# A change to a kernel

A Trainium2 kernel in raw Bass. Each change is traced through the code before it is run; then its result is given, and at the end why.

## The inputs

From the reference program:

~~~python
kernel_name = 'mk_decoder_postln_d1_seqx_r8_4365b9'
~~~

The reference program's inputs, by name, type and shape:

~~~text
x: float32 [8, 128, 128]
ctx_1024: float32 [8, 77, 128]
L0_attn_w_qkv: float32 [128, 3072]
L0_attn_w_conv: float32 [16, 1, 13, 1]
L0_attn_w_fc: float32 [1024, 128]
L0_attn_b_fc: float32 [128]
L0_ffn_gate_w: float32 [128, 8]
L0_ffn_w1: float32 [8, 128, 512]
L0_ffn_b1: float32 [8, 512]
L0_ffn_w2: float32 [8, 512, 128]
L0_ffn_b2: float32 [8, 128]
~~~

## The kernel

This version passes the check below. Parts that the changes do not touch are left out, as marked.

~~~python
from contextlib import ExitStack
import concourse.bass as bass
from concourse import mybir
F32 = mybir.dt.float32
U32 = mybir.dt.uint32
ALU = mybir.AluOpType
ACT = mybir.ActivationFunctionType
AX_X = mybir.AxisListType.X
P = 128
B, N, D = 8, 128, 128
H, DH = 16, 64
M = 32
L = N // M
ITERS = 6
K = 13
S = 77
E, F = 8, 512
FK = F // P
PAIRS = H // 2
HG = H // 4
GROUPS = B * HG
CH = 4
GC = GROUPS // CH
NB = B * N // P + E - 1
EPS = 1e-5
BANK = 512
def cubic_factors():
    r = 4.0
    for _ in range(60):
        r -= (((r - 7) * r + 15) * r - 13) / ((3 * r - 14) * r + 15)
    return r, r - 7, 13 / r
ROOT, QB, QA = cubic_factors()
def program(nc, x, ctx_in, w_qkv, w_conv, w_fc, b_fc, gate_w, w1, b1, w2, b2, out):
    ctx = ExitStack()
    with ctx:
        def sb(name, shape, dtype=F32):
            return ctx.enter_context(nc.sbuf_tensor(name, shape, dtype))
        def sem(name):
            return ctx.enter_context(nc.semaphore(name))
        bank = [ctx.enter_context(nc.psum_tensor(f"bank{i}", [P, BANK], F32)) for i in range(8)]
        ident = sb("ident", [P, P])
        eye_a = sb("eye_a", [P, M])
        ones = sb("ones", [1, P])
# ... lines 44 to 47 left out
        WT = sb("WT", [P, 3, PAIRS, D])
        wfc = sb("wfc", [P, PAIRS, D])
        NV = sb("NV", [P, H, D])
        qkl = sb("qkl", [P, PAIRS, 2, B * M])
        GG = sb("GG", [P, B, 2, H, M])
        A1 = sb("A1", [P, B, H, M])
        E3 = sb("E3", [P, B, HG, N])
        E3T = sb("E3T", [P, 2, BANK])
        YT = sb("YT", [P, 2, BANK])
        A2 = sb("A2", [P, GROUPS, M])
        A2T = sb("A2T", [P, GROUPS, M])
        V = sb("V", [P, GROUPS, 2, M])
        MM = sb("MM", [P, GROUPS, 2, M])
        GB = sb("GB", [P, GROUPS, M])
        Tt = sb("Tt", [P, H, N])
        taps = sb("taps", [H, K])
        tapr = sb("tapr", [H, 2 * P - 1])
        ctxn = sb("ctxn", [S, B, D])
        ctxT = sb("ctxT", [P, B, S])
# ... lines 67 to 70 left out
        b1n = sb("b1n", [E * FK, P])
        b1T = sb("b1T", [P, E * FK])
# ... lines 73 to 75 left out
        before = sb("before", [P, P])
# ... lines 77 to 84 left out
        CC = gg_flat[:, 0:4096].rearrange("p (b h m) -> p b h m", b=B, h=H)
        U = gg_flat[:, 4096:8192].rearrange("p (b g d) -> p b g d", b=B, g=HG)
        CT = A1[:].rearrange("p b h m -> p (b h m)").rearrange("p (b g n) -> p b g n", b=B, g=HG)
        xTr = GB[:].rearrange("p g m -> p (g m)").rearrange("p (b n) -> p b n", b=B)
        R = E3
# ... lines 90 to 106 left out
        Pd = qkl[:].rearrange("p a w c -> p (a w c)").rearrange("p (g c) -> p g c", g=GROUPS)
        Qd = WT[:].rearrange("p w a d -> p (w a d)").rearrange("p (s g c) -> p s g c", s=3, g=GC)
        in_x, in_wq, in_wk, in_wv = sem("in_x"), sem("in_wq"), sem("in_wk"), sem("in_wv")
        in_wfc, in_ctx, in_taps, in_bfc = sem("in_wfc"), sem("in_ctx"), sem("in_taps"), sem("in_bfc")
        in_ffn, in_b1, taps_out, in_T = sem("in_ffn"), sem("in_b1"), sem("taps_out"), sem("in_T")
        out_done = sem("out_done")
        zero_done, ident_ready, const_ready = sem("zero_done"), sem("ident_ready"), sem("const_ready")
        taps_zero, taps_rev, taps_ready, xb_ready = (sem("taps_zero"), sem("taps_rev"), sem("taps_ready"),
                                                     sem("xb_ready"))
        ve, ac = sem("vector_step"), sem("scalar_step")
# ... lines 117 to 122 left out
        GG_mm, GG_even, GG_odd = sem("GG_mm"), sem("GG_even"), sem("GG_odd")
        peak_ready, peak_mm, cinv_ready, c_mm, c_ready = (sem("peak_ready"), sem("peak_mm"), sem("cinv_ready"),
                                                          sem("c_mm"), sem("c_ready"))
        P0_mm, P0_ready = sem("P0_mm"), sem("P0_ready")
        ctxT_mm, ctxT_ready, b1T_mm, b1T_ready = sem("ctxT_mm"), sem("ctxT_ready"), sem("b1T_mm"), sem("b1T_ready")
        NV_mm, NV_ready = sem("NV_mm"), sem("NV_ready")
        sim1_mm, sim1_shift, exp1_done, rsum1, A1_ready = (sem("sim1_mm"), sem("sim1_shift"), sem("exp1_done"),
                                                           sem("rsum1"), sem("A1_ready"))
        sim3_mm, max3_ready, exp3_done, rsum3, attn3_ready = (sem("sim3_mm"), sem("max3_ready"), sem("exp3_done"),
                                                              sem("rsum3"), sem("attn3_ready"))
        E3T_mm, E3T_ready, YT_mm, YT_ready = sem("E3T_mm"), sem("E3T_ready"), sem("YT_mm"), sem("YT_ready")
        R_mm, R_ready = sem("R_mm"), sem("R_ready")
        C_mm, C_even, C_odd = sem("C_mm"), sem("C_even"), sem("C_odd")
        CT_mm, CT_even, CT_odd = sem("CT_mm"), sem("CT_even"), sem("CT_odd")
        PV_mm, MQ_ready, QM_mm, V_ready = sem("PV_mm"), sem("MQ_ready"), sem("QM_mm"), sem("V_ready")
        U_mm, U_even, U_odd = sem("U_mm"), sem("U_even"), sem("U_odd")
        Pd_zero, Qd_zero = sem("Pd_zero"), sem("Qd_zero")
# ... lines 140 to 156 left out
        padded = nc.dram_tensor("padded_taps", (H, 2 * P - 1), F32)
        xs_dram = nc.dram_tensor("sorted_tokens", (NB * P, D), F32)
        ys_dram = nc.dram_tensor("sorted_outputs", (NB * P, D), F32)
# ... lines 160 to 170 left out
        def stat(name, lo=0, n=None):
            a, k = cols[name]
            return st[:, a + lo:a + lo + (k if n is None else n)]
        steps = ITERS * CH
        def v_count(k):
            return 5 * (k + 1) if k < steps - CH else 5 * (steps - CH) + 4 * (k + 1 - (steps - CH))
        def slot_rows(t):
            return t.ap().rearrange("(j p) d -> p j d", p=P)
        def quad(q):
            return slice(M * q, M * (q + 1))
# ... lines 181 to 214 left out
        def _(pool):
# ... lines 216 to 240 left out
            nc.gpsimd.tensor_scalar(tapr[:, P - 1:P], tapr[:, P - 1:P], 1.0, None, ALU.add).then_inc(taps_ready, 1)
            pool.wait_ge(ident_ready, 1)
            for q in range(4):
                eye = ident[quad(q), quad(q)]
                nc.gpsimd.tensor_scalar(eye_a[quad(q), :], eye, QA, None, ALU.mult).then_inc(const_ready, 1)
            pool.wait_ge(const_ready, 1 + E + 4)
            pool.wait_ge(xT_ready, 2)
            nc.gpsimd.tensor_copy(xTr, xT[:].rearrange("p (b n) -> p b n", b=B)[:, :, ::-1]).then_inc(xTr_ready, 1)
            pool.wait_ge(in_bfc, 16)
            nc.gpsimd.tensor_tensor(xb[:], x_sb[:], bfc[:].unsqueeze(1).broadcast_to([P, B, D]), ALU.add
                                    ).then_inc(xb_ready, 1)
            pool.wait_ge(GG_mm, H)
            nc.gpsimd.memset(Pd, 0.0).then_inc(Pd_zero, 1)
            pool.wait_ge(NV_mm, 2)
            nc.gpsimd.memset(Qd, 0.0).then_inc(Qd_zero, 1)
            for b in range(B):
                pool.wait_ge(rsum3, b + 1)
                nc.gpsimd.tensor_tensor(E3[:, b], E3[:, b], stat("r3", HG * b, HG).unsqueeze(2)
                                        .broadcast_to([P, HG, N]), ALU.mult).then_inc(attn3_ready, 1)
                pool.wait_ge(rsum1, b + 1)
                nc.gpsimd.tensor_tensor(A1[:, b], A1[:, b], stat("rs1", H * b, H).unsqueeze(2)
                                        .broadcast_to([P, H, M]), ALU.mult).then_inc(A1_ready, 1)
            pool.wait_ge(QM_mm, steps)
            nc.gpsimd.memset(xs, 0.0).then_inc(xs_zero, 1)
            pool.wait_ge(x2_ready, B)
            pool.wait_ge(xs_cleared, 16)
            pool.wait_ge(slot_ready, 1)
            for b in range(B):
                nc.gpsimd.indirect_dma_start(out=xs_dram.ap(), out_offset=bass.IndirectOffsetOnAxis(slot_u[:, b:b + 1], 0),
                                             in_=x2[:, b, :], in_offset=None).then_inc(xs_sent, 16)
            pool.wait_ge(ys_sent, 16 * NB)
            for b in range(B):
                nc.gpsimd.indirect_dma_start(out=yg[:, b, :], out_offset=None, in_=ys_dram.ap(),
# ... lines 274 to 276 left out
        def _(pe):
# ... lines 278 to 309 left out
            for h in range(H):
                if h < 2:
                    pe.wait_ge(sim2_shift, h + 1)
                if h >= 8:
                    pe.wait_ge(GG_even if h % 2 == 0 else GG_odd, (h - 8) // 2 + 1)
                k = slice(DH * (h % 2), DH * (h % 2) + DH)
                mm(bank[(2 + h) % 8][:, 0:256], WT[k, 0, h // 2, :], qkl[k, h // 2, 1, :], start=True, stop=True)
                mm(bank[(2 + h) % 8][:, 256:512], WT[k, 1, h // 2, :], qkl[k, h // 2, 0, :],
                   start=True, stop=True).then_inc(GG_mm, 1)
            pe.wait_ge(in_wfc, 16)
            pe.wait_ge(GG_odd, 7)
            pe.wait_ge(GG_even, 8)
            for p in range(PAIRS):
                for w in range(2):
                    k = slice(DH * w, DH * w + DH)
                    c = P * (p % 4)
                    i = mm(bank[(5 + p // 4 + 2 * w) % 8][:, c:c + P], WT[k, 2, p, :], wfc[k, p, :],
                           start=True, stop=True)
                if p % 4 == 3:
                    i.then_inc(NV_mm, 1)
            pe.wait_ge(in_ctx, 16)
            pe.wait_ge(GG_odd, 8)
            pe.wait_ge(in_b1, 16)
            for b in range(B):
                i = tr(bank[1][:, S * (b % 4):S * (b % 4) + S], ctxn[:, b, :], ident[0:S, 0:S])
                if b == 3:
                    i.then_inc(ctxT_mm, 1)
                    pe.wait_ge(ctxT_ready, 1)
            i.then_inc(ctxT_mm, 1)
            pe.wait_ge(ctxT_ready, 2)
            tr(bank[1][:, 0:E * FK], b1n[:], ident[0:E * FK, 0:E * FK]).then_inc(b1T_mm, 1)
            pe.wait_ge(peak_ready, 1)
            for w in range(2):
                i = tr(bank[2][0:1, P * w:P * w + P], stat("peak", w, 1), ident[:])
            i.then_inc(peak_mm, 1)
            pe.wait_ge(const_ready, 1)
            pe.wait_ge(cinv_ready, 1)
            mm(bank[2][:, 256:257], ones[:], stat("cinv")[0:1, :], start=True, stop=True).then_inc(c_mm, 1)
            pe.wait_ge(A2T_ready, 1)
            for g in range(GROUPS):
                for q in range(4):
                    t = A2T[quad(q), g, :]
                    i = mm(bank[3 + g // 16][quad(q), M * (g % 16):M * (g % 16) + M], t, t, start=True, stop=True)
                if g % 16 == 15:
                    i.then_inc(P0_mm, 1)
            pe.wait_ge(b1T_ready, 1)
            pe.wait_ge(c_ready, 1)
            pe.wait_ge(NV_ready, 2)
            pe.wait_ge(P0_ready, 12)
            pe.wait_ge(xTr_ready, 1)
            for s in range(B + 5):
                if s < B:
                    if s >= 2:
                        pe.wait_ge(sim1_shift, s - 1)
                    mm(bank[1 + s % 2][:], xTr[:, s, :], GG[:, s, 0].rearrange("p h m -> p (h m)"),
                       start=True, stop=True).then_inc(sim1_mm, 1)
                    if s >= 2:
                        pe.wait_ge(exp3_done, HG * (s - 1))
                    for g in range(HG):
                        i = mm(bank[5 + s % 2][:, N * g:N * g + N], GG[:, s, 1, 4 * g:4 * g + 4].rearrange("p h m -> p (h m)"),
                               xT[:, N * s:N * s + N], start=True, stop=True)
                    i.then_inc(sim3_mm, 1)
                if 3 <= s < B + 3:
                    b = s - 3
                    pe.wait_ge(attn3_ready, b + 1)
                    if b >= 1:
# ... lines 376 to 379 left out
                if 4 <= s < B + 4:
                    b = s - 4
                    pe.wait_ge(E3T_ready, b + 1)
                    if b >= 1:
                        pe.wait_ge(YT_ready, b)
                    mm(bank[0][:], x_sb[:, b, :], E3T[:, b % 2, :], start=True, stop=True).then_inc(YT_mm, 1)
                if s >= 5:
                    b = s - 5
                    pe.wait_ge(YT_ready, b + 1)
                    if b >= 2:
                        pe.wait_ge(R_ready, b - 1)
                    for h in range(H):
                        i = mm(bank[3 + b % 2][quad(h % 4), P * (h // 4):P * (h // 4) + P],
                               YT[:, b % 2, M * h:M * h + M], NV[:, h, :], start=True, stop=True)
                    i.then_inc(R_mm, 1)
            pe.wait_ge(A1_ready, B)
            pe.wait_ge(in_T, 16)
            pe.wait_ge(R_ready, B)
            for p in range(PAIRS):
                for w in range(2):
                    i = mm(bank[p][:, 256 * w:256 * w + 256], Tt[:, 2 * p + w, :], A1[:, :, 2 * p + w, :],
                           start=True, stop=True)
                i.then_inc(C_mm, 1)
            pe.wait_ge(C_even, 4)
            pe.wait_ge(C_odd, 4)
            for b in range(B):
                for g in range(HG):
                    i = tr(bank[b][:, N * g:N * g + N], CC[:, b, 4 * g:4 * g + 4].rearrange("p h m -> p (h m)"), ident[:])
                i.then_inc(CT_mm, 1)
            pe.wait_ge(CT_even, 4)
            pe.wait_ge(CT_odd, 4)
            pe.wait_ge(const_ready, 1 + E + 4)
            for k in range(steps + 2):
                if k < steps:
                    c = k % CH
                    if k >= CH:
                        pe.wait_ge(V_ready, 5 * (k - CH + 1))
                    if k >= 2:
                        pe.wait_ge(MQ_ready, 5 * (k - 1))
# ... lines 419 to 422 left out
                if k >= 2:
# ... lines 424 to 426 left out
                    if j >= 2:
                        pe.wait_ge(V_ready, v_count(j - 2))
                    for g in range(GC):
                        i = mm(bank[2 + c % 2][:, 64 * g + M * last:64 * g + 64], Qd[:, j % 3, g, :],
                               MM[:, GC * c + g, 1 if last else 0:2, :], start=True, stop=True)
                    i.then_inc(QM_mm, 1)
            for b in range(B):
                if b % 2 == 0:
                    pe.wait_ge(V_ready, v_count(steps - CH + b // 2))
                if b >= 4:
                    pe.wait_ge(U_even if b % 2 == 0 else U_odd, (b - 4) // 2 + 1)
                for g in range(HG):
                    i = mm(bank[4 + b % 4][:, D * g:D * g + D], Pd[:, HG * b + g, :], R[:, b, g, :],
                           start=True, stop=True)
                i.then_inc(U_mm, 1)
            for b in range(B):
                pe.wait_ge(U_even if b % 2 == 0 else U_odd, b // 2 + 1)
                for g in range(HG):
                    i = mm(bank[b // 4][:, D * (b % 4):D * (b % 4) + D], CT[:, b, g, :], U[:, b, g, :],
                           start=(g == 0), stop=(g == HG - 1))
                if b % 4 == 3:
                    i.then_inc(attn_mm, 1)
# ... lines 449 to 529 left out
        def _(act):
# ... lines 531 to 534 left out
            for n in range(6):
                act.wait_ge(WT_mm, n + 1)
                nc.scalar.copy(WT[:, n // 2, 4 * (n % 2):4 * (n % 2) + 4, :],
                               bank[(4 + n) % 8][:].rearrange("p (a d) -> p a d", a=4)).then_inc(WT_ready, 1)
                if n in (1, 3):
                    i = n // 2
                    act.wait_ge(sim2_shift, i + 1)
                    nc.scalar.activation(A2[:, 16 * i:16 * i + 16], A2[:, 16 * i:16 * i + 16], ACT.Exp,
                                         scale=DH ** -0.5 / L / L).then_inc(sim2_exp, 1)
            for h in range(0, H, 2):
                act.wait_ge(GG_mm, h + 1)
                nc.scalar.copy(GG[:, :, :, h, :].rearrange("p b w m -> p w b m"),
                bank[(2 + h) % 8][:].rearrange("p (w b m) -> p w b m", w=2, b=B)).then_inc(GG_even, 1)
            for n in range(2):
                act.wait_ge(NV_mm, n + 1)
                for w in range(2):
                    i = nc.scalar.copy(NV[:, 8 * n + w:8 * n + 8:2, :],
                                       bank[(5 + n + 2 * w) % 8][:].rearrange("p (a d) -> p a d", a=4))
                    i.then_inc(NV_ready if w else ac, 1)
            for n in range(2):
                act.wait_ge(ctxT_mm, n + 1)
                nc.scalar.copy(ctxT[:, 4 * n:4 * n + 4, :], bank[1][:, 0:4 * S].rearrange("p (a s) -> p a s", a=4)
                               ).then_inc(ctxT_ready, 1)
            act.wait_ge(b1T_mm, 1)
            nc.scalar.copy(b1T[:], bank[1][:, 0:E * FK]).then_inc(b1T_ready, 1)
            act.wait_ge(c_ready, 1)
            for n in range(2):
                act.wait_ge(P0_mm, n + 1)
                nc.scalar.activation(V[:, 16 * n:16 * n + 16, 0, :], bank[3 + n][:].rearrange("p (g m) -> p g m", g=16),
                                     ACT.Copy, scale=stat("c")).then_inc(P0_ready, 1)
                for q in range(4):
                    if n == 0 and q == 0:
                        act.wait_ge(Pd_zero, 1)
                    nc.scalar.activation(Pd[quad(q), 16 * n:16 * n + 16, quad(q)],
                                         bank[3 + n][quad(q), :].rearrange("p (g m) -> p g m", g=16),
                                         ACT.Copy, scale=stat("c")[quad(q), :]).then_inc(P0_ready, 1)
                nc.scalar.activation(V[:, 16 * n:16 * n + 16, 1, :], A2[:, 16 * n:16 * n + 16], ACT.Copy,
                                     scale=stat("c")).then_inc(P0_ready, 1)
            for s in range(B + 5):
                if s < B:
                    act.wait_ge(sim1_shift, s + 1)
                    nc.scalar.activation(A1[:, s], A1[:, s], ACT.Exp, scale=DH ** -0.5 / L).then_inc(exp1_done, 1)
                    act.wait_ge(max3_ready, s + 1)
                    for g in range(HG):
                        nc.scalar.activation(E3[:, s, g, :], bank[5 + s % 2][:, N * g:N * g + N], ACT.Exp,
                                             bias=stat("nm3", HG * s + g, 1), scale=DH ** -0.5 / L,
                                             accum_out=stat("s3", HG * s + g, 1)).then_inc(exp3_done, 1)
                if 4 <= s < B + 4:
                    act.wait_ge(YT_mm, s - 3)
                    nc.scalar.copy(YT[:, (s - 4) % 2, :], bank[0][:]).then_inc(YT_ready, 1)
                if s >= 5:
                    b = s - 5
                    act.wait_ge(R_mm, b + 1)
                    nc.scalar.copy(R[:, b], bank[3 + b % 2][:].rearrange("p (g d) -> p g d", g=HG)).then_inc(R_ready, 1)
            for p in range(1, PAIRS, 2):
                act.wait_ge(C_mm, p + 1)
                nc.scalar.copy(CC[:, :, 2 * p:2 * p + 2].rearrange("p b h m -> p h b m"), bank[p][:].rearrange("p (h b m) -> p h b m", h=2, b=B)
                               ).then_inc(C_odd, 1)
            for b in range(1, B, 2):
                act.wait_ge(CT_mm, b + 1)
                nc.scalar.copy(CT[:, b], bank[b][:].rearrange("p (g n) -> p g n", g=HG)).then_inc(CT_odd, 1)
            for k in range(steps):
                c, last = k % CH, k >= steps - CH
                act.wait_ge(QM_mm, k + 1)
                if not last:
                    nc.scalar.mul(V[:, GC * c:GC * c + GC],
                                  bank[2 + c % 2][:].rearrange("p (g w m) -> p g w m", g=GC, w=2),
                                  0.25).then_inc(V_ready, 1)
                for q in range(4):
                    ps = bank[2 + c % 2][quad(q), :].rearrange("p (g w m) -> p g w m", g=GC, w=2)
                    nc.scalar.mul(Pd[quad(q), GC * c:GC * c + GC, quad(q)], ps[:, :, 1 if last else 0, :],
                                  0.25).then_inc(V_ready, 1)
            for b in range(1, B, 2):
                act.wait_ge(U_mm, b + 1)
                nc.scalar.copy(U[:, b], bank[4 + b % 4][:].rearrange("p (g d) -> p g d", g=HG)).then_inc(U_odd, 1)
            act.wait_ge(var_ready, 1)
            nc.scalar.activation(stat("sd"), stat("sd"), ACT.Sqrt).then_inc(std_ready, 1)
            for n in range(2):
                act.wait_ge(cs_mm, n + 1)
                nc.scalar.activation(gx[:, 4 * n:4 * n + 4, :], bank[2 + n][0:S, :].rearrange("p (b n) -> p b n", b=4),
                                     ACT.Gelu_apprx_tanh).then_inc(gx_ready, 1)
            act.wait_ge(var_ready, 2)
            nc.scalar.activation(stat("sd"), stat("sd"), ACT.Sqrt).then_inc(std_ready, 1)
            act.wait_ge(gate_shift, 1)
            nc.scalar.activation(stat("gp"), stat("gp"), ACT.Exp).then_inc(gate_exp, 1)
            act.wait_ge(expert_ready, 1)
            experts = [act.value_load(expert_u[0:1, j:j + 1], min_val=0, max_val=E - 1) for j in range(NB)]
            for j in range(NB):
# ... lines 623 to 631 left out
        def _(dve):
            v = nc.vector
            count = [0]
            def step(ins):
                ins.then_inc(ve, 1)
                count[0] += 1
            def settle():
                dve.wait_ge(ve, count[0])
# ... lines 640 to 670 left out
            step(v.tensor_reduce(stat("peak", 0, 1), stat("cs"), AX_X, ALU.max))
            v.tensor_reduce(stat("peak", 1, 1), stat("rows"), AX_X, ALU.max).then_inc(peak_ready, 1)
            for h in range(1, H, 2):
                dve.wait_ge(GG_mm, h + 1)
                v.tensor_copy(GG[:, :, :, h, :].rearrange("p b w m -> p w b m"),
                bank[(2 + h) % 8][:].rearrange("p (w b m) -> p w b m", w=2, b=B)).then_inc(GG_odd, 1)
            dve.wait_ge(peak_mm, 1)
            step(v.tensor_reduce(stat("pk")[0:1, :], bank[2][0:1, 0:256].rearrange("p (w n) -> p w n", w=2),
                                 AX_X, ALU.max))
            settle()
            step(v.tensor_tensor(stat("prod")[0:1, :], stat("pk", 0, 1)[0:1, :], stat("pk", 1, 1)[0:1, :], ALU.mult))
            settle()
            v.reciprocal(stat("cinv")[0:1, :], stat("prod")[0:1, :]).then_inc(cinv_ready, 1)
            dve.wait_ge(c_mm, 1)
            v.tensor_copy(stat("c"), bank[2][:, 256:257]).then_inc(c_ready, 1)
            for s in range(B + 3):
                if s < B:
                    ps = bank[1 + s % 2][:].rearrange("p (h m) -> p h m", h=H)
# ... lines 689 to 694 left out
                    v.tensor_tensor(A1[:, s], ps, stat("mx1", H * s, H).unsqueeze(2).broadcast_to([P, H, M]),
                                    ALU.subtract).then_inc(sim1_shift, 1)
                    v.tensor_scalar(stat("nm3", HG * s, HG), stat("nm3", HG * s, HG), -DH ** -0.5 / L, None,
                                    ALU.mult).then_inc(max3_ready, 1)
# ... lines 699 to 704 left out
                if 1 <= s < B + 1:
                    b = s - 1
                    dve.wait_ge(exp3_done, HG * (b + 1))
                    v.reciprocal(stat("r3", HG * b, HG), stat("s3", HG * b, HG)).then_inc(rsum3, 1)
                    dve.wait_ge(exp1_done, b + 1)
                    step(v.tensor_reduce(stat("rs1", H * b, H), A1[:, b], AX_X, ALU.add))
                    settle()
                    v.reciprocal(stat("rs1", H * b, H), stat("rs1", H * b, H)).then_inc(rsum1, 1)
            for p in range(0, PAIRS, 2):
                dve.wait_ge(C_mm, p + 1)
                v.tensor_copy(CC[:, :, 2 * p:2 * p + 2].rearrange("p b h m -> p h b m"), bank[p][:].rearrange("p (h b m) -> p h b m", h=2, b=B)
                              ).then_inc(C_even, 1)
            for b in range(0, B, 2):
                dve.wait_ge(CT_mm, b + 1)
                v.tensor_copy(CT[:, b], bank[b][:].rearrange("p (g n) -> p g n", g=HG)).then_inc(CT_even, 1)
            dve.wait_ge(Qd_zero, 1)
            dve.wait_ge(const_ready, 1 + E + 4)
            for k in range(steps):
                c = k % CH
                g = slice(GC * c, GC * c + GC)
                if k >= CH:
                    dve.wait_ge(V_ready, 5 * (k - CH) + 1)
                else:
                    dve.wait_ge(P0_ready, 6 * (c // 2 + 1))
                step(v.scalar_tensor_tensor(out=GB[:, g], in0=V[:, g, 0, :], scalar=QB,
                                            in1=eye_a[:].unsqueeze(1).broadcast_to([P, GC, M]),
                                            op0=ALU.mult, op1=ALU.add))
                dve.wait_ge(PV_mm, k + 1)
                ps = bank[c % 2][:].rearrange("p (g w m) -> p g w m", g=GC, w=2)
                v.scalar_tensor_tensor(out=MM[:, g].rearrange("p g w m -> p (g w m)"),
                                       in0=V[:, g].rearrange("p g w m -> p (g w m)"), scalar=ROOT,
                                       in1=bank[c % 2][:], op0=ALU.mult, op1=ALU.subtract).then_inc(MQ_ready, 1)
                settle()
                if k >= 3:
                    dve.wait_ge(QM_mm, k - 2)
                for q in range(4):
                    v.tensor_tensor(Qd[quad(q), k % 3, :, quad(q)], GB[quad(q), g], ps[quad(q), :, 0, :], ALU.add
                                    ).then_inc(MQ_ready, 1)
            for b in range(0, B, 2):
                dve.wait_ge(U_mm, b + 1)
                v.tensor_copy(U[:, b], bank[4 + b % 4][:].rearrange("p (g d) -> p g d", g=HG)).then_inc(U_even, 1)
            def layer_norm(n, src, dst, ready):
                settle()
                for b in range(B):
                    step(v.bn_stats(stat("bn", 6 * b, 6), src[:, b, :]))
                settle()
                for b in range(B):
                    step(v.bn_aggr(stat("mv", 2 * b, 2), stat("bn", 6 * b, 6)))
                settle()
                v.tensor_scalar(stat("sd"), stat("mv").rearrange("p (b w) -> p b w", w=2)[:, :, 1], EPS, None,
                                ALU.add).then_inc(var_ready, 1)
                dve.wait_ge(std_ready, n + 1)
                step(v.reciprocal(stat("rstd"), stat("sd")))
                settle()
                for b in range(B):
                    v.tensor_scalar(dst[:, b, :], src[:, b, :], stat("mv", 2 * b, 1), stat("rstd", b, 1),
                                    ALU.subtract, ALU.mult).then_inc(ready, 1)
            dve.wait_ge(xb_ready, 1)
            for n in range(2):
                dve.wait_ge(attn_mm, n + 1)
                step(v.tensor_tensor(y[:, 4 * n:4 * n + 4, :], xb[:, 4 * n:4 * n + 4, :],
                                     bank[n][:].rearrange("p (b d) -> p b d", b=4), ALU.add))
            layer_norm(0, y, x1, x1_ready)
            for n in range(2):
                dve.wait_ge(x1T_mm, n + 1)
# ... lines 770 to 868 left out
INS = ["x", "ctx_1024", "L0_attn_w_qkv", "L0_attn_w_conv", "L0_attn_w_fc", "L0_attn_b_fc", "L0_ffn_gate_w",
       "L0_ffn_w1", "L0_ffn_b1", "L0_ffn_w2", "L0_ffn_b2"]
def kernel(**inputs):
# ... lines 872 to 876 left out
    for name in INS:
        a = np.ascontiguousarray(inputs[name])
        arrays["in_" + name] = a
        args.append(nc.dram_tensor("in_" + name, a.shape, mybir.dt.from_np(a.dtype), kind="ExternalInput").ap())
    args.append(nc.dram_tensor("out_x", (B, N, D), F32, kind="ExternalOutput").ap())
# ... lines 882 to 885 left out
~~~

## The check

Each version is built for the chip and then run in the instruction-level simulator with its race detector on. The run must end, and the outputs must be finite and agree with the reference within bounds. A version can fail by a data race, a semaphore race, a deadlock, NaN or inf, wrong values, a read of memory that it has not written, or a refusal by the build. The simulator fills memory that was never written with NaN and refuses most reads of bytes that still belong to an earlier tile.

## Change 1, to the kernel above

~~~diff
--- before.py
+++ after.py
@@ -123,7 +123,7 @@
         GG_mm, GG_even, GG_odd = sem("GG_mm"), sem("GG_even"), sem("GG_odd")
         peak_ready, peak_mm, cinv_ready, c_mm, c_ready = (sem("peak_ready"), sem("peak_mm"), sem("cinv_ready"),
                                                           sem("c_mm"), sem("c_ready"))
-        P0_mm, P0_ready = sem("P0_mm"), sem("P0_ready")
+        P0_mm, P0_ready, W0_ready = sem("P0_mm"), sem("P0_ready"), sem("W0_ready")
         ctxT_mm, ctxT_ready, b1T_mm, b1T_ready = sem("ctxT_mm"), sem("ctxT_ready"), sem("b1T_mm"), sem("b1T_ready")
         NV_mm, NV_ready = sem("NV_mm"), sem("NV_ready")
         sim1_mm, sim1_shift, exp1_done, rsum1, A1_ready = (sem("sim1_mm"), sem("sim1_shift"), sem("exp1_done"),
@@ -251,8 +251,10 @@
                                     ).then_inc(xb_ready, 1)
             pool.wait_ge(GG_mm, H)
             nc.gpsimd.memset(Pd, 0.0).then_inc(Pd_zero, 1)
-            pool.wait_ge(NV_mm, 2)
-            nc.gpsimd.memset(Qd, 0.0).then_inc(Qd_zero, 1)
+            pool.wait_ge(c_ready, 1)
+            for n in range(2):
+                nc.gpsimd.tensor_scalar(V[:, 16 * n:16 * n + 16, 1, :], A2[:, 16 * n:16 * n + 16], stat("c"), None,
+                                        ALU.mult).then_inc(W0_ready, 1)
             for b in range(B):
                 pool.wait_ge(rsum3, b + 1)
                 nc.gpsimd.tensor_tensor(E3[:, b], E3[:, b], stat("r3", HG * b, HG).unsqueeze(2)
@@ -260,6 +262,8 @@
                 pool.wait_ge(rsum1, b + 1)
                 nc.gpsimd.tensor_tensor(A1[:, b], A1[:, b], stat("rs1", H * b, H).unsqueeze(2)
                                         .broadcast_to([P, H, M]), ALU.mult).then_inc(A1_ready, 1)
+            pool.wait_ge(NV_mm, 2)
+            nc.gpsimd.memset(Qd, 0.0).then_inc(Qd_zero, 1)
             pool.wait_ge(QM_mm, steps)
             nc.gpsimd.memset(xs, 0.0).then_inc(xs_zero, 1)
             pool.wait_ge(x2_ready, B)
@@ -316,46 +320,38 @@
                 mm(bank[(2 + h) % 8][:, 0:256], WT[k, 0, h // 2, :], qkl[k, h // 2, 1, :], start=True, stop=True)
                 mm(bank[(2 + h) % 8][:, 256:512], WT[k, 1, h // 2, :], qkl[k, h // 2, 0, :],
                    start=True, stop=True).then_inc(GG_mm, 1)
+            pe.wait_ge(peak_ready, 1)
+            pe.wait_ge(GG_even, 7)
+            for w in range(2):
+                i = tr(bank[6][0:1, P * w:P * w + P], stat("peak", w, 1), ident[:])
+            i.then_inc(peak_mm, 1)
+            def head_values(n, first, second):
+                for p in range(4 * n, 4 * n + 4):
+                    for w in range(2):
+                        k = slice(DH * w, DH * w + DH)
+                        c = P * (p % 4)
+                        i = mm(bank[second if w else first][:, c:c + P], WT[k, 2, p, :], wfc[k, p, :],
+                               start=True, stop=True)
+                i.then_inc(NV_mm, 1)
+            def context_transposed(n):
+                for b in range(4 * n, 4 * n + 4):
+                    i = tr(bank[7][:, S * (b % 4):S * (b % 4) + S], ctxn[:, b, :], ident[0:S, 0:S])
+                i.then_inc(ctxT_mm, 1)
+            def squares(n):
+                for g in range(16 * n, 16 * n + 16):
+                    for q in range(4):
+                        t = A2T[quad(q), g, :]
+                        i = mm(bank[3 + n][quad(q), M * (g % 16):M * (g % 16) + M], t, t, start=True, stop=True)
+                i.then_inc(P0_mm, 1)
             pe.wait_ge(in_wfc, 16)
             pe.wait_ge(GG_odd, 7)
-            pe.wait_ge(GG_even, 8)
-            for p in range(PAIRS):
-                for w in range(2):
-                    k = slice(DH * w, DH * w + DH)
-                    c = P * (p % 4)
-                    i = mm(bank[(5 + p // 4 + 2 * w) % 8][:, c:c + P], WT[k, 2, p, :], wfc[k, p, :],
-                           start=True, stop=True)
-                if p % 4 == 3:
-                    i.then_inc(NV_mm, 1)
-            pe.wait_ge(in_ctx, 16)
-            pe.wait_ge(GG_odd, 8)
-            pe.wait_ge(in_b1, 16)
-            for b in range(B):
-                i = tr(bank[1][:, S * (b % 4):S * (b % 4) + S], ctxn[:, b, :], ident[0:S, 0:S])
-                if b == 3:
-                    i.then_inc(ctxT_mm, 1)
-                    pe.wait_ge(ctxT_ready, 1)
-            i.then_inc(ctxT_mm, 1)
-            pe.wait_ge(ctxT_ready, 2)
-            tr(bank[1][:, 0:E * FK], b1n[:], ident[0:E * FK, 0:E * FK]).then_inc(b1T_mm, 1)
-            pe.wait_ge(peak_ready, 1)
-            for w in range(2):
-                i = tr(bank[2][0:1, P * w:P * w + P], stat("peak", w, 1), ident[:])
-            i.then_inc(peak_mm, 1)
+            head_values(0, 4, 7)
             pe.wait_ge(const_ready, 1)
             pe.wait_ge(cinv_ready, 1)
-            mm(bank[2][:, 256:257], ones[:], stat("cinv")[0:1, :], start=True, stop=True).then_inc(c_mm, 1)
+            mm(bank[6][:, 256:257], ones[:], stat("cinv")[0:1, :], start=True, stop=True).then_inc(c_mm, 1)
             pe.wait_ge(A2T_ready, 1)
-            for g in range(GROUPS):
-                for q in range(4):
-                    t = A2T[quad(q), g, :]
-                    i = mm(bank[3 + g // 16][quad(q), M * (g % 16):M * (g % 16) + M], t, t, start=True, stop=True)
-                if g % 16 == 15:
-                    i.then_inc(P0_mm, 1)
-            pe.wait_ge(b1T_ready, 1)
-            pe.wait_ge(c_ready, 1)
-            pe.wait_ge(NV_ready, 2)
-            pe.wait_ge(P0_ready, 12)
+            pe.wait_ge(GG_even, 8)
+            pe.wait_ge(GG_odd, 8)
             pe.wait_ge(xTr_ready, 1)
             for s in range(B + 5):
                 if s < B:
@@ -363,12 +359,31 @@
                         pe.wait_ge(sim1_shift, s - 1)
                     mm(bank[1 + s % 2][:], xTr[:, s, :], GG[:, s, 0].rearrange("p h m -> p (h m)"),
                        start=True, stop=True).then_inc(sim1_mm, 1)
+                    if s == 1:
+                        pe.wait_ge(c_ready, 1)
                     if s >= 2:
                         pe.wait_ge(exp3_done, HG * (s - 1))
                     for g in range(HG):
                         i = mm(bank[5 + s % 2][:, N * g:N * g + N], GG[:, s, 1, 4 * g:4 * g + 4].rearrange("p h m -> p (h m)"),
                                xT[:, N * s:N * s + N], start=True, stop=True)
                     i.then_inc(sim3_mm, 1)
+                if s == 0:
+                    pe.wait_ge(NV_ready, 1)
+                    pe.wait_ge(in_ctx, 16)
+                    context_transposed(0)
+                    squares(0)
+                if s == 1:
+                    pe.wait_ge(ctxT_ready, 1)
+                    context_transposed(1)
+                    pe.wait_ge(in_b1, 16)
+                    tr(bank[0][:, 0:E * FK], b1n[:], ident[0:E * FK, 0:E * FK]).then_inc(b1T_mm, 1)
+                    squares(1)
+                if s == 2:
+                    pe.wait_ge(b1T_ready, 1)
+                    pe.wait_ge(ctxT_ready, 2)
+                    head_values(1, 0, 7)
+                if s == 3:
+                    pe.wait_ge(NV_ready, 2)
                 if 3 <= s < B + 3:
                     b = s - 3
                     pe.wait_ge(attn3_ready, b + 1)
@@ -386,30 +401,35 @@
                 if s >= 5:
                     b = s - 5
                     pe.wait_ge(YT_ready, b + 1)
+                    if b < 2:
+                        pe.wait_ge(P0_ready, 5 * (b + 1))
                     if b >= 2:
                         pe.wait_ge(R_ready, b - 1)
                     for h in range(H):
                         i = mm(bank[3 + b % 2][quad(h % 4), P * (h // 4):P * (h // 4) + P],
                                YT[:, b % 2, M * h:M * h + M], NV[:, h, :], start=True, stop=True)
                     i.then_inc(R_mm, 1)
+            def convolution(first):
+                for p in range(first, first + 4):
+                    if p >= 4:
+                        pe.wait_ge(C_even if p % 2 == 0 else C_odd, (p - 4) // 2 + 1)
+                    for w in range(2):
+                        i = mm(bank[4 + p % 4][:, 256 * w:256 * w + 256], Tt[:, 2 * p + w, :], A1[:, :, 2 * p + w, :],
+                               start=True, stop=True)
+                    i.then_inc(C_mm, 1)
+            pe.wait_ge(W0_ready, 2)
+            pe.wait_ge(YT_ready, B)
+            pe.wait_ge(sim1_shift, B)
+            pe.wait_ge(exp3_done, HG * B)
+            pe.wait_ge(R_ready, B - 1)
+            pe.wait_ge(in_T, 16)
             pe.wait_ge(A1_ready, B)
-            pe.wait_ge(in_T, 16)
-            pe.wait_ge(R_ready, B)
-            for p in range(PAIRS):
-                for w in range(2):
-                    i = mm(bank[p][:, 256 * w:256 * w + 256], Tt[:, 2 * p + w, :], A1[:, :, 2 * p + w, :],
-                           start=True, stop=True)
-                i.then_inc(C_mm, 1)
-            pe.wait_ge(C_even, 4)
-            pe.wait_ge(C_odd, 4)
-            for b in range(B):
-                for g in range(HG):
-                    i = tr(bank[b][:, N * g:N * g + N], CC[:, b, 4 * g:4 * g + 4].rearrange("p h m -> p (h m)"), ident[:])
-                i.then_inc(CT_mm, 1)
-            pe.wait_ge(CT_even, 4)
-            pe.wait_ge(CT_odd, 4)
-            pe.wait_ge(const_ready, 1 + E + 4)
             for k in range(steps + 2):
+                if k == steps:
+                    pe.wait_ge(R_ready, B)
+                    convolution(0)
+                if k == steps + 1:
+                    convolution(4)
                 if k < steps:
                     c = k % CH
                     if k >= CH:
@@ -430,19 +450,29 @@
                         i = mm(bank[2 + c % 2][:, 64 * g + M * last:64 * g + 64], Qd[:, j % 3, g, :],
                                MM[:, GC * c + g, 1 if last else 0:2, :], start=True, stop=True)
                     i.then_inc(QM_mm, 1)
-            for b in range(B):
-                if b % 2 == 0:
-                    pe.wait_ge(V_ready, v_count(steps - CH + b // 2))
+            pe.wait_ge(C_even, 4)
+            pe.wait_ge(C_odd, 4)
+            for b in range(B):
+                if b >= 4:
+                    pe.wait_ge(CT_even if b % 2 == 0 else CT_odd, (b - 4) // 2 + 1)
+                for g in range(HG):
+                    i = tr(bank[4 + b % 4][:, N * g:N * g + N], CC[:, b, 4 * g:4 * g + 4].rearrange("p h m -> p (h m)"),
+                           ident[:])
+                i.then_inc(CT_mm, 1)
+            pe.wait_ge(V_ready, v_count(steps - 1))
+            for b in range(B):
                 if b >= 4:
                     pe.wait_ge(U_even if b % 2 == 0 else U_odd, (b - 4) // 2 + 1)
                 for g in range(HG):
-                    i = mm(bank[4 + b % 4][:, D * g:D * g + D], Pd[:, HG * b + g, :], R[:, b, g, :],
+                    i = mm(bank[b % 4][:, D * g:D * g + D], Pd[:, HG * b + g, :], R[:, b, g, :],
                            start=True, stop=True)
                 i.then_inc(U_mm, 1)
+            pe.wait_ge(CT_even, 4)
+            pe.wait_ge(CT_odd, 4)
             for b in range(B):
                 pe.wait_ge(U_even if b % 2 == 0 else U_odd, b // 2 + 1)
                 for g in range(HG):
-                    i = mm(bank[b // 4][:, D * (b % 4):D * (b % 4) + D], CT[:, b, g, :], U[:, b, g, :],
+                    i = mm(bank[4 + b // 4][:, D * (b % 4):D * (b % 4) + D], CT[:, b, g, :], U[:, b, g, :],
                            start=(g == 0), stop=(g == HG - 1))
                 if b % 4 == 3:
                     i.then_inc(attn_mm, 1)
@@ -545,31 +575,29 @@
                 act.wait_ge(GG_mm, h + 1)
                 nc.scalar.copy(GG[:, :, :, h, :].rearrange("p b w m -> p w b m"),
                 bank[(2 + h) % 8][:].rearrange("p (w b m) -> p w b m", w=2, b=B)).then_inc(GG_even, 1)
-            for n in range(2):
+            def head_values(n, first, second):
                 act.wait_ge(NV_mm, n + 1)
-                for w in range(2):
-                    i = nc.scalar.copy(NV[:, 8 * n + w:8 * n + 8:2, :],
-                                       bank[(5 + n + 2 * w) % 8][:].rearrange("p (a d) -> p a d", a=4))
-                    i.then_inc(NV_ready if w else ac, 1)
-            for n in range(2):
+                nc.scalar.copy(NV[:, 8 * n:8 * n + 8:2, :], bank[first][:].rearrange("p (a d) -> p a d", a=4)
+                               ).then_inc(ac, 1)
+                nc.scalar.copy(NV[:, 8 * n + 1:8 * n + 8:2, :], bank[second][:].rearrange("p (a d) -> p a d", a=4)
+                               ).then_inc(NV_ready, 1)
+            def context_transposed(n):
                 act.wait_ge(ctxT_mm, n + 1)
-                nc.scalar.copy(ctxT[:, 4 * n:4 * n + 4, :], bank[1][:, 0:4 * S].rearrange("p (a s) -> p a s", a=4)
+                nc.scalar.copy(ctxT[:, 4 * n:4 * n + 4, :], bank[7][:, 0:4 * S].rearrange("p (a s) -> p a s", a=4)
                                ).then_inc(ctxT_ready, 1)
-            act.wait_ge(b1T_mm, 1)
-            nc.scalar.copy(b1T[:], bank[1][:, 0:E * FK]).then_inc(b1T_ready, 1)
-            act.wait_ge(c_ready, 1)
-            for n in range(2):
+            def first_P(n, quads):
                 act.wait_ge(P0_mm, n + 1)
-                nc.scalar.activation(V[:, 16 * n:16 * n + 16, 0, :], bank[3 + n][:].rearrange("p (g m) -> p g m", g=16),
-                                     ACT.Copy, scale=stat("c")).then_inc(P0_ready, 1)
-                for q in range(4):
-                    if n == 0 and q == 0:
-                        act.wait_ge(Pd_zero, 1)
+                if 0 in quads:
+                    act.wait_ge(c_ready, 1)
+                    act.wait_ge(Pd_zero, 1)
+                    nc.scalar.activation(V[:, 16 * n:16 * n + 16, 0, :],
+                                         bank[3 + n][:].rearrange("p (g m) -> p g m", g=16),
+                                         ACT.Copy, scale=stat("c")).then_inc(P0_ready, 1)
+                for q in quads:
                     nc.scalar.activation(Pd[quad(q), 16 * n:16 * n + 16, quad(q)],
                                          bank[3 + n][quad(q), :].rearrange("p (g m) -> p g m", g=16),
                                          ACT.Copy, scale=stat("c")[quad(q), :]).then_inc(P0_ready, 1)
-                nc.scalar.activation(V[:, 16 * n:16 * n + 16, 1, :], A2[:, 16 * n:16 * n + 16], ACT.Copy,
-                                     scale=stat("c")).then_inc(P0_ready, 1)
+            head_values(0, 4, 7)
             for s in range(B + 5):
                 if s < B:
                     act.wait_ge(sim1_shift, s + 1)
@@ -579,6 +607,20 @@
                         nc.scalar.activation(E3[:, s, g, :], bank[5 + s % 2][:, N * g:N * g + N], ACT.Exp,
                                              bias=stat("nm3", HG * s + g, 1), scale=DH ** -0.5 / L,
                                              accum_out=stat("s3", HG * s + g, 1)).then_inc(exp3_done, 1)
+                if s == 0:
+                    context_transposed(0)
+                if s == 1:
+                    first_P(0, (0, 1))
+                    context_transposed(1)
+                    act.wait_ge(b1T_mm, 1)
+                    nc.scalar.copy(b1T[:], bank[0][:, 0:E * FK]).then_inc(b1T_ready, 1)
+                if s == 2:
+                    head_values(1, 0, 7)
+                    first_P(0, (2, 3))
+                if s == 3:
+                    first_P(1, (0, 1))
+                if s == 4:
+                    first_P(1, (2, 3))
                 if 4 <= s < B + 4:
                     act.wait_ge(YT_mm, s - 3)
                     nc.scalar.copy(YT[:, (s - 4) % 2, :], bank[0][:]).then_inc(YT_ready, 1)
@@ -586,15 +628,14 @@
                     b = s - 5
                     act.wait_ge(R_mm, b + 1)
                     nc.scalar.copy(R[:, b], bank[3 + b % 2][:].rearrange("p (g d) -> p g d", g=HG)).then_inc(R_ready, 1)
-            for p in range(1, PAIRS, 2):
-                act.wait_ge(C_mm, p + 1)
-                nc.scalar.copy(CC[:, :, 2 * p:2 * p + 2].rearrange("p b h m -> p h b m"), bank[p][:].rearrange("p (h b m) -> p h b m", h=2, b=B)
-                               ).then_inc(C_odd, 1)
-            for b in range(1, B, 2):
-                act.wait_ge(CT_mm, b + 1)
-                nc.scalar.copy(CT[:, b], bank[b][:].rearrange("p (g n) -> p g n", g=HG)).then_inc(CT_odd, 1)
             for k in range(steps):
                 c, last = k % CH, k >= steps - CH
+                if k >= steps - 2:
+                    for p in (1, 3) if k == steps - 2 else (5, 7):
+                        act.wait_ge(C_mm, p + 1)
+                        nc.scalar.copy(CC[:, :, 2 * p:2 * p + 2].rearrange("p b h m -> p h b m"),
+                                       bank[4 + p % 4][:].rearrange("p (h b m) -> p h b m", h=2, b=B)
+                                       ).then_inc(C_odd, 1)
                 act.wait_ge(QM_mm, k + 1)
                 if not last:
                     nc.scalar.mul(V[:, GC * c:GC * c + GC],
@@ -605,8 +646,11 @@
                     nc.scalar.mul(Pd[quad(q), GC * c:GC * c + GC, quad(q)], ps[:, :, 1 if last else 0, :],
                                   0.25).then_inc(V_ready, 1)
             for b in range(1, B, 2):
+                act.wait_ge(CT_mm, b + 1)
+                nc.scalar.copy(CT[:, b], bank[4 + b % 4][:].rearrange("p (g n) -> p g n", g=HG)).then_inc(CT_odd, 1)
+            for b in range(1, B, 2):
                 act.wait_ge(U_mm, b + 1)
-                nc.scalar.copy(U[:, b], bank[4 + b % 4][:].rearrange("p (g d) -> p g d", g=HG)).then_inc(U_odd, 1)
+                nc.scalar.copy(U[:, b], bank[b % 4][:].rearrange("p (g d) -> p g d", g=HG)).then_inc(U_odd, 1)
             act.wait_ge(var_ready, 1)
             nc.scalar.activation(stat("sd"), stat("sd"), ACT.Sqrt).then_inc(std_ready, 1)
             for n in range(2):
@@ -675,14 +719,14 @@
                 v.tensor_copy(GG[:, :, :, h, :].rearrange("p b w m -> p w b m"),
                 bank[(2 + h) % 8][:].rearrange("p (w b m) -> p w b m", w=2, b=B)).then_inc(GG_odd, 1)
             dve.wait_ge(peak_mm, 1)
-            step(v.tensor_reduce(stat("pk")[0:1, :], bank[2][0:1, 0:256].rearrange("p (w n) -> p w n", w=2),
+            step(v.tensor_reduce(stat("pk")[0:1, :], bank[6][0:1, 0:256].rearrange("p (w n) -> p w n", w=2),
                                  AX_X, ALU.max))
             settle()
             step(v.tensor_tensor(stat("prod")[0:1, :], stat("pk", 0, 1)[0:1, :], stat("pk", 1, 1)[0:1, :], ALU.mult))
             settle()
             v.reciprocal(stat("cinv")[0:1, :], stat("prod")[0:1, :]).then_inc(cinv_ready, 1)
             dve.wait_ge(c_mm, 1)
-            v.tensor_copy(stat("c"), bank[2][:, 256:257]).then_inc(c_ready, 1)
+            v.tensor_copy(stat("c"), bank[6][:, 256:257]).then_inc(c_ready, 1)
             for s in range(B + 3):
                 if s < B:
                     ps = bank[1 + s % 2][:].rearrange("p (h m) -> p h m", h=H)
@@ -710,13 +754,6 @@
                     step(v.tensor_reduce(stat("rs1", H * b, H), A1[:, b], AX_X, ALU.add))
                     settle()
                     v.reciprocal(stat("rs1", H * b, H), stat("rs1", H * b, H)).then_inc(rsum1, 1)
-            for p in range(0, PAIRS, 2):
-                dve.wait_ge(C_mm, p + 1)
-                v.tensor_copy(CC[:, :, 2 * p:2 * p + 2].rearrange("p b h m -> p h b m"), bank[p][:].rearrange("p (h b m) -> p h b m", h=2, b=B)
-                              ).then_inc(C_even, 1)
-            for b in range(0, B, 2):
-                dve.wait_ge(CT_mm, b + 1)
-                v.tensor_copy(CT[:, b], bank[b][:].rearrange("p (g n) -> p g n", g=HG)).then_inc(CT_even, 1)
             dve.wait_ge(Qd_zero, 1)
             dve.wait_ge(const_ready, 1 + E + 4)
             for k in range(steps):
@@ -725,7 +762,8 @@
                 if k >= CH:
                     dve.wait_ge(V_ready, 5 * (k - CH) + 1)
                 else:
-                    dve.wait_ge(P0_ready, 6 * (c // 2 + 1))
+                    dve.wait_ge(P0_ready, 5 * (c // 2 + 1))
+                    dve.wait_ge(W0_ready, c // 2 + 1)
                 step(v.scalar_tensor_tensor(out=GB[:, g], in0=V[:, g, 0, :], scalar=QB,
                                             in1=eye_a[:].unsqueeze(1).broadcast_to([P, GC, M]),
                                             op0=ALU.mult, op1=ALU.add))
@@ -740,9 +778,16 @@
                 for q in range(4):
                     v.tensor_tensor(Qd[quad(q), k % 3, :, quad(q)], GB[quad(q), g], ps[quad(q), :, 0, :], ALU.add
                                     ).then_inc(MQ_ready, 1)
+            for p in range(0, PAIRS, 2):
+                dve.wait_ge(C_mm, p + 1)
+                v.tensor_copy(CC[:, :, 2 * p:2 * p + 2].rearrange("p b h m -> p h b m"),
+                              bank[4 + p % 4][:].rearrange("p (h b m) -> p h b m", h=2, b=B)).then_inc(C_even, 1)
+            for b in range(0, B, 2):
+                dve.wait_ge(CT_mm, b + 1)
+                v.tensor_copy(CT[:, b], bank[4 + b % 4][:].rearrange("p (g n) -> p g n", g=HG)).then_inc(CT_even, 1)
             for b in range(0, B, 2):
                 dve.wait_ge(U_mm, b + 1)
-                v.tensor_copy(U[:, b], bank[4 + b % 4][:].rearrange("p (g d) -> p g d", g=HG)).then_inc(U_even, 1)
+                v.tensor_copy(U[:, b], bank[b % 4][:].rearrange("p (g d) -> p g d", g=HG)).then_inc(U_even, 1)
             def layer_norm(n, src, dst, ready):
                 settle()
                 for b in range(B):
@@ -763,7 +808,7 @@
             for n in range(2):
                 dve.wait_ge(attn_mm, n + 1)
                 step(v.tensor_tensor(y[:, 4 * n:4 * n + 4, :], xb[:, 4 * n:4 * n + 4, :],
-                                     bank[n][:].rearrange("p (b d) -> p b d", b=4), ALU.add))
+                                     bank[4 + n][:].rearrange("p (b d) -> p b d", b=4), ALU.add))
             layer_norm(0, y, x1, x1_ready)
             for n in range(2):
                 dve.wait_ge(x1T_mm, n + 1)
~~~

### Trace

1. Diff, in order.
- New semaphore `W0_ready`.
- Pool: two `tensor_scalar` writes of `V[..,1,:]` from `A2` and `stat("c")`; the `Qd` memset moves behind the `b` loop.
- PE prologue: peak and c go to bank 6. Head values use banks 4/7, then 0/7. Context uses bank 7, b1 bank 0, squares banks 3/4. All but the first head values and peak/c are interleaved into steps `s` = 0..3.
- PE: new waits in the `s` loop; convolution at `k == steps` and `steps + 1` in banks 4..7; CT in 4..7, U in 0..3, attention in 4/5.
- ACT: `head_values`, `context_transposed` and `first_P` spread over `s`; odd C copies inside the last two `k`.
- DVE: bank 6 reads, `P0_ready` counts of 5, even C and CT copies after the `k` loop, `y` from bank 4+n.

2. Bank hand-over from GG. Head h uses bank `(2+h)%8`, so the last users are h=8..15 on banks 2,3,4,5,6,7,0,1. Even heads go to ACT and odd to DVE. Peak needs bank 6 (h=12, the seventh even): `pe.wait_ge(GG_even, 7)`. `head_values(0, 4, 7)` needs h=10 (sixth even) and h=13 (seventh odd): `GG_odd, 7`. Both hold. `WT[:,2]` is copied by ACT before any GG copy, so GG_even covers it. The two row halves w=0/1 write different banks, so row tiles do not meet in a bank. The c matmul waits `cinv_ready`, which follows the DVE read of bank 6 through `settle()`.

3. Steps s=0..4 on banks. Before the loop GG_even 8 and GG_odd 8 free all remaining GG banks.
- s=0: sim1 bank 1, sim3 bank 5; `NV_ready, 1` then context in bank 7 and squares(0) in bank 3. Bank 4's copy increments only `ac`, but it precedes the NV_ready copy on ACT's strict FIFO.
- s=1: sim1 bank 2; `c_ready, 1` before sim3 in bank 6, so the DVE copy of c is finished. Context(1) waits ctxT_ready 1; b1 goes to bank 0, squares(1) to bank 4.
- s=2: b1T_ready 1 and ctxT_ready 2 free banks 0 and 7 for `head_values(1, 0, 7)`.
- s=3: NV_ready 2 before E3T. The E3T matmul lines are left out, so its bank is not printed; banks 0 and 7 are both free by then.
- s=5, b=0: bank 3 waits P0_ready 5; s=6, b=1: bank 4 waits 10.

4. Does `P0_ready` still count right? ACT gives `first_P(0,(0,1))` 1+2=3, `(0,(2,3))` 2, total 5; n=1 brings 10. DVE waits `5 * (c // 2 + 1)` = 5, 5, 10, 10. PE has waited 10 at s=6, before it reads V and Pd. The count agrees.

5. Could the interleave deadlock? PE at s=1 needs ctxT_ready 1 from ACT s=0, which needs sim1_shift 1, max3_ready 1 and ctxT_mm 1, all fed by PE s=0. PE at s=2 needs b1T_ready from ACT s=1, which needs P0_mm 1, c_ready, Pd_zero and PE's s=1 work. Pd_zero needs only GG_mm. PE at s=3 needs NV_ready 2 from ACT s=2, which needs DVE's s=2 outputs and NV_mm 2, both produced from PE s=2. PE at s=6 needs ten P0 increments, finished in ACT s=4; that needs sim1/sim3 of s=4 and P0_mm 2. No cycle.

6. Pool's new instructions. Operands are SBUF fp32, shapes [128,16,32] on both sides with a per-partition scalar; no PSUM, so the engine may run them. `stat("c")` is complete at c_ready. The old ACT read of A2 also stood behind c_ready, incremented on DVE after its own A2 statistics; part of that A2 chain is left out. V's w=0 bytes by ACT are disjoint. Readers: PE waits `W0_ready, 2`, and DVE waits `W0_ready, c // 2 + 1`. ACT's later overwrite of V follows QM_mm, hence PE's wait.

7. Is the late Qd memset safe? Qd overlies WT; the last WT reader is head_values(1), whose end is NV_mm 2, and Pool waits for 2. DVE's first Qd write waits Qd_zero after its own `s` loop; Pool needs rsum1 8 from that same loop, reached before the wait. PE reads Qd after MQ_ready. Closed.

8. PE dropped `pe.wait_ge(const_ready, 1 + E + 4)`. Is a constant unprotected? Pool waits `const_ready, 1 + E + 4` before it issues the copy that increments `xTr_ready`, and PE waits xTr_ready before the loop. The order stands transitively.

9. Entry to the `k` loop. PV takes banks 0,1 and QM 2,3. Bank 0: YT_ready 8. Banks 1,2: sim1_shift 8. Bank 3: R b=6, R_ready 7. Bank 4 is still draining b=7, but it is first touched after `R_ready, B` at k=24. Banks 5,6: exp3_done 32. Bank 7, if E3T's, is covered by E3T_ready 8 at s=11. GB over xTr: DVE has seen all sim1.

10. End of the `k` loop, steps=24. ACT k=22 waits C_mm 2 and 4; PE reaches k=24 after k=23, which needs V_ready 100 (ACT k=19) and MQ_ready 110 (DVE k=21). Convolution(0) itself has no wait. QM for j=22 needs V_ready 104 from ACT k=20. Convolution(4) at k=25 waits C_even 1,2 and C_odd 1,2. The odd ones come from ACT k=22. The even ones come after DVE's k=23, which needs PV_mm 24 and QM_mm 21, already given. ACT k=23 then waits C_mm 6 and 8; QM for j=23 needs V_ready 108 from ACT k=21. All are satisfiable. The C banks p → 4+p%4 match on PE, ACT and DVE.

11. Tail. CC covers GG columns 0..4095; the last GG reads precede C_mm on PE, whose matmuls complete in order. CT lands in A1 after all eight convolution blocks, because CT_mm follows them. CT banks 4..7 wait C_* 4, then CT_* 1,2. U in banks 0..3 waits V_ready v_count(23)=116, equal to 20*5+4*4; banks 0/1 were read by DVE before MQ_ready 120, though the line waiting for that MQ count is left out. But those 116 already follow QM of j=23, whose Qd operand DVE built last. U goes to columns 4096.., apart from CC. DVE and ACT both finish CT copies before U copies, while PE issues all CT before U: no cycle. Attention banks 4/5 wait CT_even/CT_odd 4, and DVE reads 4+n after attn_mm. Start flags on later column blocks clear only bits of finished groups.

12. PE lines after attention are left out, so their use of banks 4/5 before DVE's `y` cannot be seen. The printed later reads use banks 2/3, free after U_even/U_odd 4.

13. Weighing: no printed line leaves an access unordered, a count short or a cycle. The riskiest new access is convolution(4) overwriting banks 4..7 within the iteration tail, closed by `pe.wait_ge(C_even if p % 2 == 0 else C_odd, (p - 4) // 2 + 1)`; next is Pool's V write, closed by `pe.wait_ge(W0_ready, 2)`. The forecast is a pass, with the residual risk in the unseen bank and alias lines.

Verdict before the run: it passes the check (chance of passing: 85 in 100).

### Result

The version passed the check.

## Why change 1 passed

A near version failed with a data race:

~~~text
PsumBankConflict: PSUM bank conflict (core 0): Activation READ(bank0) and the earlier PE WRITE(bank0) both use PSUM bank 0, partitions 0-31, and nothing orders them: the earlier instruction is PE instruction #210 and engine Activation is only synchronized with PE instructions through #206.
Prior Instruction I-502 :  PE Matmult out=[dt.float32@bank0_set+128:[[512, 1], [1, 128]]] in=[dt.float32@ident_set:[[128, 128], [1, 128]], dt.float32@st_set+129:[[1152, 128], [1, 1]]] start_tensor_calc=True stop_tensor_calc=True is_transpose=True tile_size=(128, 32) tile_position=(0, 0)  update:S[peak_mm]++1
[cut]
~~~

From that version to this one:

~~~diff
--- before.py
+++ after.py
@@ -324,5 +324,5 @@
             pe.wait_ge(GG_even, 7)
             for w in range(2):
-                i = tr(bank[0][0:1, P * w:P * w + P], stat("peak", w, 1), ident[:])
+                i = tr(bank[6][0:1, P * w:P * w + P], stat("peak", w, 1), ident[:])
             i.then_inc(peak_mm, 1)
             def head_values(n, first, second):
@@ -349,5 +349,5 @@
             pe.wait_ge(const_ready, 1)
             pe.wait_ge(cinv_ready, 1)
-            mm(bank[0][:, 256:257], ones[:], stat("cinv")[0:1, :], start=True, stop=True).then_inc(c_mm, 1)
+            mm(bank[6][:, 256:257], ones[:], stat("cinv")[0:1, :], start=True, stop=True).then_inc(c_mm, 1)
             pe.wait_ge(A2T_ready, 1)
             pe.wait_ge(GG_even, 8)
@@ -360,4 +360,6 @@
                     mm(bank[1 + s % 2][:], xTr[:, s, :], GG[:, s, 0].rearrange("p h m -> p (h m)"),
                        start=True, stop=True).then_inc(sim1_mm, 1)
+                    if s == 1:
+                        pe.wait_ge(c_ready, 1)
                     if s >= 2:
                         pe.wait_ge(exp3_done, HG * (s - 1))
@@ -374,5 +376,4 @@
                     pe.wait_ge(ctxT_ready, 1)
                     context_transposed(1)
-                    pe.wait_ge(c_ready, 1)
                     pe.wait_ge(in_b1, 16)
                     tr(bank[0][:, 0:E * FK], b1n[:], ident[0:E * FK, 0:E * FK]).then_inc(b1T_mm, 1)
@@ -719,5 +720,5 @@
                 bank[(2 + h) % 8][:].rearrange("p (w b m) -> p w b m", w=2, b=B)).then_inc(GG_odd, 1)
             dve.wait_ge(peak_mm, 1)
-            step(v.tensor_reduce(stat("pk")[0:1, :], bank[0][0:1, 0:256].rearrange("p (w n) -> p w n", w=2),
+            step(v.tensor_reduce(stat("pk")[0:1, :], bank[6][0:1, 0:256].rearrange("p (w n) -> p w n", w=2),
                                  AX_X, ALU.max))
             settle()
@@ -726,5 +727,5 @@
             v.reciprocal(stat("cinv")[0:1, :], stat("prod")[0:1, :]).then_inc(cinv_ready, 1)
             dve.wait_ge(c_mm, 1)
-            v.tensor_copy(stat("c"), bank[0][:, 256:257]).then_inc(c_ready, 1)
+            v.tensor_copy(stat("c"), bank[6][:, 256:257]).then_inc(c_ready, 1)
             for s in range(B + 3):
                 if s < B:
~~~

The tight place is the peak transpose, issued right after the head loop behind `pe.wait_ge(GG_even, 7)`. Head h uses `bank[(2 + h) % 8]`. The seventh even head is h=12, in bank 6, so that wait frees exactly the bank that `tr(bank[6][0:1, P * w:P * w + P], ...)` writes.

The near version kept the same wait but wrote bank 0, which holds h=14, the eighth even head. The scalar copy of h=14 waits only for `GG_mm` 15, so nothing orders it against the later transpose. The message reports this: Activation READ(bank0) against the PE Matmult I-502 that updates `peak_mm`. The numbers fit the h=14 copy: counting back from #210, the second peak transpose, #209 is the first, #208 and #207 are the matmuls of h=15, and #206 is the matmul of h=14 that brings `GG_mm` to 15.

Moving to bank 6 creates a new neighbour, because sim3 at s=1 writes `bank[5 + s % 2]`, also bank 6. `if s == 1: pe.wait_ge(c_ready, 1)` now stands before it, so the DVE reads of peak and c are finished. The `GG_even` 8 wait comes before the main loop, too late for the peak.

The deciding rule is in the message: two engines on one PSUM bank and partitions need an order. The Trainium skill's PSUM page says the same per bank and 32-partition quadrant.

On a chip. No chip run of this version is shown, and a pass in the simulator leaves that open.

The trace in hindsight. The forecast was right. Step 2 decided it: it mapped heads 8..15 to banks 2,3,4,5,6,7,0,1 and matched the seventh even head to bank 6. Step 3 closed the other side with `c_ready` before sim3 at s=1. One clause is too narrow: step 5 says that Pd_zero needs only GG_mm, but Pool first passes its printed waits on `ident_ready`, `const_ready`, `xT_ready` and `in_bfc`. The conclusion of no cycle is unaffected. Recounted: `P0_ready` 5 and 10, V_ready 100, 104, 108 and 116, MQ_ready 110 and 120 all agree with the code.

Steps 3 (E3T bank), 6 (A2 chain), 9 (DVE's waits on `sim1_mm`), 11 (the MQ wait) and 12 (PE after attention) rested partly on left-out lines. The pass settles those doubts for the simulator only. Step 13 ranked `convolution(4)` as riskiest, while the near version broke at the peak transpose.

To carry over. When a small matmul or transpose is moved ahead of a wait and put in a reused PSUM bank, map the counted wait to the exact head whose copy drains that bank. Then find the next writer of the bank and check that it waits for the new reader.
